# A change to a kernel

A Trainium2 kernel in raw Bass. Each change is traced through the code before it is run; then its result is given, and at the end why.

## The inputs

From the reference program:

~~~python
kernel_name = 'mk_decoder_preln_d2_seqx_r8_617a9c'
~~~

The reference program's inputs, by name, type and shape:

~~~text
x: float32 [8, 256, 128]
ctx_1024: float32 [8, 256, 128]
mask_SxS2_ik0: int32 [256, 256]
L0_attn_A_real: float32 [128]
L0_attn_A_imag: float32 [128]
L0_attn_B: float32 [128, 128]
L0_attn_C: float32 [128, 128]
L0_xattn_Wq: float32 [128, 128]
L0_xattn_bq: float32 [128]
L0_xattn_Wk: float32 [128, 128]
L0_xattn_bk: float32 [128]
L0_xattn_Wv: float32 [128, 128]
L0_xattn_bv: float32 [128]
L0_xattn_Wo: float32 [128, 128]
L0_xattn_bo: float32 [128]
L0_ffn_Wg: float32 [128, 128]
L0_ffn_bg: float32 [128]
L0_ffn_We: float32 [8, 128, 128]
L0_ffn_be: float32 [8, 128]
L1_attn_bv_q: float32 [128]
L1_attn_bv_k: float32 [128]
L1_attn_bv_v: float32 [128]
L1_xattn_Wq: float32 [128, 128]
L1_xattn_bq: float32 [128]
L1_xattn_Wk: float32 [128, 128]
L1_xattn_bk: float32 [128]
L1_xattn_Wv: float32 [128, 128]
L1_xattn_bv: float32 [128]
L1_xattn_Wo: float32 [128, 128]
L1_xattn_bo: float32 [128]
L1_ffn_Wg: float32 [8, 128]
L1_ffn_W1: float32 [8, 256, 128]
L1_ffn_W2: float32 [8, 128, 256]
L1_ffn_W3: float32 [8, 256, 128]
~~~

## The kernel

This version passes the check below. Parts that the changes do not touch are left out, as marked.

~~~python
from contextlib import ExitStack
import concourse.bass as bass
from concourse import mybir
ALU = mybir.AluOpType
ACT = mybir.ActivationFunctionType
AX = mybir.AxisListType
F32 = mybir.dt.float32
BF16 = mybir.dt.bfloat16
I32 = mybir.dt.int32
U32 = mybir.dt.uint32
P = 128
B, S, D = 8, 256, 128
NT = B * S // P
H, HD = 16, 8
E = 8
HID = 256
CAP = B * S // E
LANES = 4
ROUNDS = B // LANES
NLN = 6
SCALE = 1.0 / float(HD) ** 0.5
BIG = -1.0e30
DT = 0.01
SPLITS = 6
MROW = SPLITS * HD
KROWS = MROW + 3
NTILE = 16
NQUAD = 4
def decoder(nc, a, out):
    ctx = ExitStack()
    with ctx:
        def sb(name, shape, dt=F32):
            return ctx.enter_context(nc.sbuf_tensor(name, shape, dt))
        def sem(name):
            return ctx.enter_context(nc.semaphore(name))
        def lanes(name, shape, dt=F32):
            return [sb(f"{name}{p}", shape, dt) for p in range(LANES)]
        def bank(name):
            return ctx.enter_context(nc.psum_tensor(name, [P, 512], F32))
# ... lines 40 to 45 left out
        work_ps = lane_ps + quad_ps
        value_ps = st_ps + score_ps
        def out_ps(p):
            return lane_ps[p % 2] if p < LANES - 1 else score_ps[0]
# ... lines 50 to 61 left out
        WQ, WK, WV, WO, SB, SC = 0, 2, 4, 6, 8, 9
# ... lines 63 to 66 left out
        cols = sb("cols", [P, 12])
        CQ, CK, CAR, CAI, CSQ, CSK = 0, 2, 4, 5, 6, 7
# ... lines 69 to 82 left out
        sv = sb("sv", [P, 32])
        x_all = sb("x_all", [P, NT, D])
        z6 = sb("z6", [P, NT, D])
        nat = z6[:, 0:10, :]
        stat = lanes("stat", [P, 2, 6])
        mv = lanes("mv", [P, 2, 2])
        rstd = lanes("rstd", [P, 6])
        z = lanes("z", [P, 2, D])
        zT = lanes("zT", [P, S])
        probs_all = sb("probs_all", [P, 16, S])
        probs = [probs_all[:, 2 * i:2 * i + 2, :] for i in range(8)]
        zm = [probs_all[:, 0:E, :], probs_all[:, E:2 * E, :]]
        wa = [probs_all[:, 4 * p:4 * p + 2, :] for p in range(LANES)]
        ga = [probs_all[:, 4 * p + 2:4 * p + 4, :] for p in range(LANES)]
        ha = wa
        ytmp = lanes("ytmp", [P, S])
        parts = lanes("parts", [P, 3, S], BF16)
        rest = lanes("rest", [P, S])
# ... lines 101 to 144 left out
        U, M, F, DB = (uthr[:, i:i + 1] for i in range(4))
# ... lines 146 to 155 left out
        def dram(name, shape, dt):
            return nc.dram_tensor(name, shape, dt, kind="Internal").ap()
# ... lines 158 to 163 left out
        act_setup, dve_setup = sem("act_setup"), sem("dve_setup")
        setup_ps, setup_act, setup_dve = sem("setup_ps"), sem("setup_act"), sem("setup_dve")
        dve_chain = sem("dve_chain")
        tab_sq, tab_pow = sem("tab_sq"), sem("tab_pow")
        ctx_ld = [sem(f"ctx_ld{p}") for p in range(LANES)]
        ctxT_psum, ctxT_ready = sem("ctxT_psum"), sem("ctxT_ready")
        k_psum, k_split = sem("k_psum"), sem("k_split")
        v_psum, v_ready = sem("v_psum"), sem("v_ready")
        mv_psum, mv_ready = sem("mv_psum"), sem("mv_ready")
        k_stored = [sem(f"k_stored{p}") for p in range(LANES)]
        k_stacked = [sem(f"k_stacked{p}") for p in range(LANES)]
        ln_stats, ln_rstd, z_ready = sem("ln_stats"), sem("ln_rstd"), sem("z_ready")
        zT_psum, zT_ready = sem("zT_psum"), sem("zT_ready")
# ... lines 177 to 179 left out
        q_stored = [sem(f"q_stored{p}") for p in range(LANES)]
# ... lines 181 to 210 left out
        def nth(r, p, n=1, k=None):
            return (LANES * r + p) * n + (n if k is None else k)
        def nth_ln(r, i, p):
            return r * NLN * LANES + i * LANES + p + 1
        def nth_zp(r, i, p):
            return r * (NLN - 1) * LANES + i * LANES + p + 1
        def y_no(r, i, p):
            return (r * 5 + i) * LANES + p + 1
        def tile_no(r, l, p, u):
            return ((r * 2 + l) * LANES + p) * NTILE + u
        def wait(eng, s, v):
            if isinstance(v, int) and v <= 0:
                return
            eng.wait_ge(s, v)
        def head_at(h):
            return 64 * (h // 8), h % 8
        def xs(r, p):
            return x_all[:, bass.ds(2 * (LANES * r + p), 2), :] if not isinstance(r, int) else \
                x_all[:, 2 * (LANES * r + p):2 * (LANES * r + p) + 2, :]
        def z6s(r, p):
            t = 2 * (LANES * r + p)
            return z6[:, bass.ds(t, 2), :] if not isinstance(r, int) else z6[:, t:t + 2, :]
        def rounds(eng, body):
            body(0)
            for r in range(1, ROUNDS):
                body(r)
        turn = [([nat[:, i, :] for i in range(4 * j, 4 * j + 4)], wT[:, 4 * j:4 * j + 4, :]) for j in range(2)]
        turn.append(([nat[:, 8, :], nat[:, 9, :]], wT[:, 8:10, :]))
        for src, dst in ((w1n, w1T), (w3n, w3T)):
# ... lines 240 to 242 left out
        NSMALL = 3
        N_SMALL = 15 + 4 + 6 + 4
        POOL_SETUP = 34 + 7 * LANES
        NTURN = len(turn)
        @block.sync
        def _(sp):
# ... lines 249 to 272 left out
            K_PARTS, Q_PARTS = ((0, 0, 0), (1, 1), (2,)), ((0, 1, 2), (0, 1), (0,))
            def store_parts(p, scr, plan, s):
                slot = 0
                for run in plan:
                    n = len(run)
                    src = parts[p][:, run[0]:run[0] + 1, :].to_broadcast([P, n, S]) if run[0] == run[-1] else \
                        parts[p][:, 0:n, :]
                    sp.dma_start(scr[slot:slot + n].rearrange("s p n -> p s n"), src).then_inc(s, 16)
                    slot += n
            def load_stack(dst, scr, s):
                rows_ = scr.rearrange("s (d e t) n -> e (s d) t n", d=HD, e=2)
                for e in range(2):
                    sp.dma_start(dst[64 * e:64 * e + MROW, :, :], rows_[e]).then_inc(s, 16)
            def stack_q(r, l, p):
                sp.wait_ge(q_stored[p], 16 * 3 * (2 * r + l + 1))
                load_stack(qst[p], qscr[p], q_stacked[p])
            def body(r):
                for p in range(LANES):
                    if r > 0:
                        sp.wait_ge(y_psum, y_no(r - 1, 3, p))
                    sp.dma_start(ctx_in[p][:, :, :],
                                 a["ctx_1024"][LANES * r + p].rearrange("(t p) d -> p t d", p=P)).then_inc(ctx_ld[p], 16)
                for l in range(2):
                    for p in range(LANES):
                        sp.wait_ge(k_split, nth(r, p) + l * LANES + r * LANES)
                        store_parts(p, kscr[l][p], K_PARTS, k_stored[p])
                    for p in range(LANES):
                        sp.wait_ge(k_stored[p], 16 * 3 * (2 * r + l + 1))
                        load_stack(kst[l][p], kscr[l][p], k_stacked[p])
                for l in range(2):
                    for p in range(LANES):
                        sp.wait_ge(q_split, nth(r, p) + l * LANES + r * LANES)
                        store_parts(p, qscr[p], Q_PARTS, q_stored[p])
                        if p > 0:
                            stack_q(r, l, p - 1)
                    stack_q(r, l, LANES - 1)
                    for p in range(LANES):
                        sp.wait_ge(m_split, nth(r, p) + l * LANES + r * LANES)
                        sp.dma_start(mscr[p], mparts[p][:, :, :]).then_inc(m_stored[p], 16)
                        sp.wait_ge(m_stored[p], 16 * (2 * r + l + 1))
                        for e in range(2):
                            sp.dma_start(qst[p][64 * e + MROW:64 * e + KROWS, :, :],
                                         mscr[p][8 * e:8 * e + 8].rearrange("t j n -> j t n")).then_inc(m_stacked[p], 16)
# ... lines 316 to 323 left out
        def _(pool):
            n = [0]
            def step(ins):
                n[0] += 1
                ins.then_inc(pool_step, 1)
                pool.wait_ge(pool_step, n[0])
# ... lines 330 to 367 left out
                step(pool.memset(rstd[p][:, 4:6], -0.5))
            pool.memset(rdec[:, :], 1.0).then_inc(pool_const, 1)
            pool.wait_ge(tab_sq, 1)
            pool.tensor_tensor(sv[:, 12:13], sv[:, 10:11], sv[:, 11:12], ALU.pow).then_inc(tab_pow, 1)
            def norm(r, i, p):
                pool.wait_ge(ln_stats, nth_ln(r, i, p))
                step(pool.tensor_scalar(rstd[p][:, 0:2], mv[p][:, :, 1], 1e-5, None, ALU.add))
                pool.tensor_tensor(rstd[p][:, 2:4], rstd[p][:, 0:2], rstd[p][:, 4:6], ALU.pow).then_inc(ln_rstd, 1)
            def body(r):
                for i in range(NLN):
                    for p in range(LANES):
                        norm(r, i, p)
                    if i == 0:
                        for p in range(LANES):
                            pool.wait_ge(scan_done, nth(r, p))
                            pool.tensor_tensor(ha[p][:, 0, :], ga[p][:, 0, :], t1[:, :], ALU.mult)
                            pool.tensor_tensor(ha[p][:, 1, :], ga[p][:, 1, :], t2[:, :], ALU.mult).then_inc(h_ready, 1)
            rounds(pool, body)
            pool.wait_ge(rows_out, 32)
            for k in range(2 * E):
# ... lines 388 to 404 left out
        def _(act):
            def copy(o, i):
                return act.activation(o, i, ACT.Copy)
# ... lines 408 to 411 left out
            for i in range(0, NTURN, 2):
                act.wait_ge(setup_ps, i + 1)
                n = len(turn[i][0]) * P
                src, dst = banks[i % 6][:, 0:n].rearrange("p (k n) -> p k n", n=P), turn[i][1]
                if i == 0:
                    src = src.rearrange("p k (h d) -> p k h d", d=HD)
                    dst = dst.rearrange("p k (d h) -> p k h d", d=HD)
                copy(dst, src).then_inc(setup_act, 1)
            def zt(r, i, p):
                act.wait_ge(zT_psum, nth_zp(r, i, p))
                copy(zT[p][:, :], work_ps[p][:, 0:S]).then_inc(zT_ready, 1)
            def exps(r, l, p, v):
                n = tile_no(r, l, p, v)
                act.wait_ge(st_psum, n + 1)
                wait(act, pv_done, (n // 4 if isinstance(n, int) else quad_no(r, l, p, v // 4)) - 1)
                act.activation(probs[v % 8][:, :, :], st_ps[v % 2][:, :], ACT.Exp, scale=SCALE).then_inc(exp_done, 1)
            def quad_no(r, l, p, q):
                return ((r * 2 + l) * LANES + p) * NQUAD + q
            def evac(r, l, p, q):
                n = quad_no(r, l, p, q)
                act.wait_ge(pv_done, n + 1)
                wait(act, t_psum, n - 1)
                copy(oT[q % 2][:, :], quad_ps[q % 2][:, 0:S]).then_inc(o_evac, 1)
            def turned_out(r, l, p):
                act.wait_ge(attT_psum, r * 2 * LANES + l * LANES + p + 1)
                copy(attT[p], out_ps(p)[:, 0:S]).then_inc(attT_ready, 1)
            def body(r):
                for p in range(LANES):
                    act.wait_ge(ctxT_psum, nth(r, p))
                    copy(ctxT[p][:, :], work_ps[p][:, 0:S]).then_inc(ctxT_ready, 1)
                for l in range(2):
                    for p in range(LANES):
                        act.wait_ge(v_psum, r * 2 * LANES + l * LANES + p + 1)
                        copy(vx[l][p][:, :, :, 0:HD],
                             value_ps[p][:, 0:S].rearrange("p (t h d) -> p t h d", h=H, d=HD)).then_inc(v_ready, 1)
                for p in range(LANES):
                    act.wait_ge(mv_psum, nth(r, p))
                    copy(mvx[p][:, :, :, :], value_ps[p][:, 0:2 * H * 9]).then_inc(mv_ready, 1)
                for p in range(LANES):
                    zt(r, 0, p)
                for l in range(2):
                    if l == 1:
                        for p in range(LANES):
                            zt(r, 2, p)
                        for p in range(LANES):
                            act.wait_ge(lg_psum, nth(r, p))
                            copy(lexp[p][:, :, :], work_ps[p][:, S:2 * S]).then_inc(lg_copied, 1)
                        for p in range(LANES):
                            act.wait_ge(lg_max, nth(r, p))
                            for t in range(2):
                                ins = act.activation(th[p][:, P * t:P * t + P], lexp[p][:, t, :], ACT.Exp,
                                                     bias=lmax[p][:, 2 + t:3 + t], accum_out=lmax[p][:, 4 + t:5 + t])
                            ins.then_inc(lg_exp, 1)
                        for p in range(LANES):
                            act.wait_ge(hotT_psum, nth(r, p))
                            copy(hotT[p][:, :], work_ps[p][0:E, 0:S])
                            copy(hotTb[p][:, :], work_ps[p][0:E, 0:S]).then_inc(hotT_ready, 1)
                        for p in range(LANES):
                            act.wait_ge(zT_psum, nth_zp(r, 3, p))
                            act.activation(kb[p][:, :], work_ps[p][:, 0:S], ACT.Sign).then_inc(sign_ready, 1)
                        for p in range(LANES):
                            act.wait_ge(sg_psum, nth(r, p))
                            act.activation(th[p][:, :], work_ps[p][:, 0:384], ACT.Tanh,
                                           scale=2.0 / float(D) ** 0.5).then_inc(tanh_done, 1)
                    for p in range(LANES):
                        zt(r, 1 + 3 * l, p)
                    for p in range(LANES):
                        if l == 1:
                            act.wait_ge(m_neg, nth(r, p))
                            act.activation(emx[p][:, :, :], emx[p][:, :, :], ACT.Exp).then_inc(emx_ready, 1)
                        for q in range(NQUAD):
                            for i in range(4):
                                exps(r, l, p, 4 * q + i)
                            if q == 0 and p > 0:
                                turned_out(r, l, p - 1)
                            if q >= 1:
                                evac(r, l, p, q - 1)
                        evac(r, l, p, NQUAD - 1)
                    turned_out(r, l, LANES - 1)
            rounds(act, body)
            for j in range(4):
                act.wait_ge(zT6_psum, j + 1)
                copy(zT6[:, 4 * j:4 * j + 4, :], banks[j][:, :]).then_inc(zT6_ready, 1)
            act.wait_ge(nm_ready, 1)
            act.activation(ex[:, :], sc[:, :], ACT.Exp, bias=g[:, 2:3]).then_inc(gate_exp, 1)
            for e in range(E):
                act.wait_ge(xgT_psum, e + 1)
                copy(xgT[:, 2 * e:2 * e + 2, :], lane_ps[e % 2][:, 0:S]).then_inc(xgT_ready, 1)
                act.wait_ge(ws_psum, e + 1)
                act.activation(wslot[:, 2 * e:2 * e + 2], lane_ps[e % 2][:, S:S + 2], ACT.Exp,
                               bias=nm8[:, e:e + 1]).then_inc(wslot_ready, 1)
            for e in range(E):
                act.wait_ge(up_psum, e + 1)
# ... lines 505 to 508 left out
        def _(pe):
# ... lines 510 to 536 left out
            def quad_no(r, l, p, q):
                return ((r * 2 + l) * LANES + p) * NQUAD + q
            def zt(r, i, p):
                pe.wait_ge(z_ready, nth_ln(r, i, p))
                for t in range(2):
                    ins = tr(work_ps[p][:, P * t:P * t + P], z[p][:, t, :], ident[:, :])
                ins.then_inc(zT_psum, 1)
            def score_tile(r, l, p, u):
                n = tile_no(r, l, p, u)
                if u == 0:
                    pe.wait_ge(q_stacked[p], 16 * 2 * (2 * r + l + 1))
                    if l == 0:
                        pe.wait_ge(k_stacked[p], 16 * 4 * (r + 1))
                wait(pe, s_maxed, n - 1)
                qt, pair = u // 8, u % 8
                for i in range(2):
                    r0, t = head_at(2 * pair + i)
                    ins = mm(score_ps[u % 2][:, S * i:S * i + S], qst[p][r0:r0 + MROW, t, P * qt:P * qt + P],
                             kst[l][p][r0:r0 + MROW, t, :], start=True, stop=True)
                ins.then_inc(s_psum, 1)
            def st_tile(r, l, p, v):
                n = tile_no(r, l, p, v)
                if v == 0:
                    pe.wait_ge(m_stacked[p], 16 * 2 * (2 * r + l + 1))
                wait(pe, exp_done, n - 1)
                pair, kt = v // 2, v % 2
                if l == 1:
                    mm(st_ps[v % 2][:, :], identb[:, :], mbias[:, kt, :].unsqueeze(1).to_broadcast([P, 2, S]),
                       start=True, stop=False)
                for i in range(2):
                    r0, t = head_at(2 * pair + i)
                    ins = mm(st_ps[v % 2][:, S * i:S * i + S], kst[l][p][r0:r0 + KROWS, t, P * kt:P * kt + P],
                             qst[p][r0:r0 + KROWS, t, :], start=(l == 0), stop=(l == 0 or i == 1))
                ins.then_inc(st_psum, 1)
            def values(r, l, p, q):
                n = quad_no(r, l, p, q)
                pe.wait_ge(exp_done, 4 * n + 4)
                if p == 0 and q == 0:
                    pe.wait_ge(q_split, (2 * r + l) * LANES + LANES)
                wait(pe, norm_done, n - 1)
                for kt in range(2):
                    for j in range(4):
                        h = 4 * q + j
                        ins = mm(quad_ps[q % 2][32 * j:32 * j + 9, 0:S], vx[l][p][:, kt, h, :],
                                 probs[(4 * q + 2 * (j // 2) + kt) % 8][:, j % 2, :], start=(kt == 0), stop=(kt == 1),
                                 skip_group_check=True)
                ins.then_inc(pv_done, 1)
            def turn_out(r, l, p, q):
                n = quad_no(r, l, p, q)
                pe.wait_ge(o_evac, n + 1)
                for t in range(2):
                    ins = tr(quad_ps[q % 2][:, S + P * t:S + P * t + P], oT[q % 2][:, P * t:P * t + P], ident[:, :])
                ins.then_inc(t_psum, 1)
            def project(ps, lhs, w, brow, done):
                for t in range(2):
                    y = ps[:, S + P * t:S + P * t + P]
                    mm(y, ones[0:1, :], rows[0:1, brow, :], start=True, stop=False)
                    ins = mm(y, lhs[:, P * t:P * t + P], w, start=False, stop=True)
                ins.then_inc(done, 1)
            def body(r):
                for p in range(LANES):
                    wait(pe, z_ready, nth_ln(r - 1, NLN - 1, p) if not isinstance(r, int) or r > 0 else 0)
                    pe.wait_ge(ctx_ld[p], 16 * (r + 1))
                    for t in range(2):
                        ins = tr(work_ps[p][:, P * t:P * t + P], ctx_in[p][:, t, :], ident[:, :])
                    ins.then_inc(ctxT_psum, 1)
                for l in range(2):
                    for p in range(LANES):
                        if l == 0:
                            pe.wait_ge(ctxT_ready, nth(r, p))
                        else:
                            pe.wait_ge(k_split, r * 2 * LANES + p + 1)
                            pe.wait_ge(v_ready, r * 2 * LANES + p + 1)
                        mm(work_ps[p][:, S:2 * S], wT[:, WK + l, :], ctxT[p], start=True, stop=True).then_inc(k_psum, 1)
                        for t in range(2):
                            v = value_ps[p][:, P * t:P * t + P]
                            mm(v, ones[0:1, :], rows[0:1, l, :], start=True, stop=False)
                            ins = mm(v, ctxT[p][:, P * t:P * t + P], wT[:, WV + l, :], start=False, stop=True)
                        ins.then_inc(v_psum, 1)
                for p in range(LANES):
                    pe.wait_ge(v_ready, r * 2 * LANES + LANES + p + 1)
                    pe.wait_ge(k_split, r * 2 * LANES + LANES + p + 1)
                    for qt in range(2):
                        for kt in range(2):
                            ins = mm(value_ps[p][:, 144 * qt:144 * qt + 144].rearrange("p (h d) -> p h d", d=9),
                                     mbar[:, kt, P * qt:P * qt + P], vx[1][p][:, kt, :, 0:9], start=(kt == 0), stop=(kt == 1))
                    ins.then_inc(mv_psum, 1)
                for p in range(LANES):
                    pe.wait_ge(mv_ready, nth(r, p))
                    zt(r, 0, p)
                for p in range(LANES):
                    pe.wait_ge(zT_ready, nth_zt(r, 0, p))
                    mm(work_ps[p][:, S:2 * S], wT[:, SB, :], zT[p][:, :], start=True, stop=True).then_inc(w_psum, 1)
                for p in range(LANES):
                    pe.wait_ge(h_ready, nth(r, p))
                    for t in range(2):
                        for i in range(2):
                            ins = mm(work_ps[p][:, S + P * t:S + P * t + P], ha[p][:, i, P * t:P * t + P], wT[:, SC, :],
                                     start=(i == 0), stop=(i == 1))
                    ins.then_inc(y_psum, 1)
                for l in range(2):
                    if l == 1:
                        ffn(r)
                        sign_attention(r)
                    for p in range(LANES):
                        zt(r, 1 + 3 * l, p)
                    for p in range(LANES):
                        pe.wait_ge(zT_ready, nth_zt(r, 1 + 3 * l, p))
                        mm(work_ps[p][:, S:2 * S], wT[:, WQ + l, :], zT[p][:, :], start=True, stop=True).then_inc(q_psum, 1)
                    for u in range(NTILE):
                        score_tile(r, l, 0, u)
                    maxima(r, l, 0)
                    for p in range(LANES):
                        attend(r, l, p)
            def nth_zt(r, i, p):
                return r * (NLN - 2) * LANES + (i - (1 if i > 3 else 0)) * LANES + p + 1
            def maxima(r, l, p):
                pe.wait_ge(s_maxed, tile_no(r, l, p, NTILE - 1) + 1)
                for t in range(2):
                    ins = tr(lane_ps[p % 2][0:H, P * t:P * t + P], mx[p][:, t, :], ident[:, :])
                ins.then_inc(mT_psum, 1)
            def turn_attention(r, l, p):
                pe.wait_ge(norm_done, quad_no(r, l, p, NQUAD - 1) + 1)
                for t in range(2):
                    ins = tr(out_ps(p)[:, P * t:P * t + P], att[p][:, t, :], ident[:, :])
                ins.then_inc(attT_psum, 1)
            def project_attention(r, l, p):
                pe.wait_ge(attT_ready, r * 2 * LANES + l * LANES + p + 1)
                project(out_ps(p), attT[p], wT[:, WO + l, :], 2 + l, y_psum)
            def attend(r, l, p):
                for q in range(NQUAD):
                    for i in range(4):
                        st_tile(r, l, p, 4 * q + i)
                        if p + 1 < LANES:
                            score_tile(r, l, p + 1, 4 * q + i)
                    if q == 0 and p > 0:
                        turn_attention(r, l, p - 1)
                    if q >= 1:
                        values(r, l, p, q - 1)
                    if q == 1 and p > 0:
                        project_attention(r, l, p - 1)
                    if q >= 2:
                        turn_out(r, l, p, q - 2)
                if p + 1 < LANES:
                    maxima(r, l, p + 1)
                values(r, l, p, NQUAD - 1)
                turn_out(r, l, p, NQUAD - 2)
                turn_out(r, l, p, NQUAD - 1)
                if p == LANES - 1:
                    turn_attention(r, l, p)
                    project_attention(r, l, p)
# ... lines 688 to 710 left out
            def spread(r, p):
                pe.wait_ge(hotT_ready, nth(r, p))
                for e in range(E):
                    if p > 0 and e % 2 == 0:
                        pe.wait_ge(zm_ready, nth(r, p - 1, E // 2, e // 2 + 1))
                    ins = mm(banks[e // 2][:, S * (e % 2):S * (e % 2) + S], selb[:, e, :], hotTb[p],
                             start=True, stop=True)
                    if e % 2 == 1:
                        ins.then_inc(bc_psum, 1)
            def sign_attention(r):
                for p in range(LANES):
                    zt(r, 3, p)
                for p in range(LANES):
                    pe.wait_ge(qb_ready, nth(r, p))
                    mm(work_ps[p][:, 0:S], kb[p][:, 0:P], qb[p][:, :], start=True, stop=True)
                    mm(work_ps[p][:, S:S + P], kb[p][:, P:S], qb[p][:, P:S], start=True, stop=True).then_inc(sg_psum, 1)
                for p in range(LANES):
                    pe.wait_ge(aw_ready, nth(r, p))
                    mm(work_ps[p][:, S:S + P], aw[p][:, 0:P], z[p][:, 0, :], start=True, stop=True)
                    mm(work_ps[p][:, S + P:2 * S], aw[p][:, P:S], z[p][:, 0, :], start=True, stop=False)
                    mm(work_ps[p][:, S + P:2 * S], aw[p][:, S:384], z[p][:, 1, :], start=False, stop=True).then_inc(y_psum, 1)
# ... lines 732 to 765 left out
            def down(e):
                pe.wait_ge(hT_ready, e + 1)
                if e >= 2:
                    pe.wait_ge(y_ready, e - 1)
                for i in range(2):
                    for t in range(2):
                        ins = mm(quad_ps[e % 2][:, P * i:P * i + P], hT[e % 2][:, t, P * i:P * i + P],
                                 w2T[:, 2 * e + t, :], start=(t == 0), stop=(t == 1))
                ins.then_inc(down_psum, 1)
# ... lines 775 to 801 left out
        def _(dve):
            n = [0]
            def link(ins):
                n[0] += 1
                ins.then_inc(dve_chain, 1)
                dve.wait_ge(dve_chain, n[0])
# ... lines 808 to 872 left out
            dve.wait_ge(dve_setup, 2)
            dve.wait_ge(ld_x, 16)
            def quad_no(r, l, p, q):
                return ((r * 2 + l) * LANES + p) * NQUAD + q
            def norm_stats(r, i, p):
                x = xs(r, p)
                dve.bn_stats(stat[p][:, 0, :], x[:, 0, :])
                link(dve.bn_stats(stat[p][:, 1, :], x[:, 1, :]))
                dve.bn_aggr(mv[p][:, 0, :], stat[p][:, 0, :])
                dve.bn_aggr(mv[p][:, 1, :], stat[p][:, 1, :]).then_inc(ln_stats, 1)
            def norm_apply(r, i, p):
                x = xs(r, p)
                o = z6s(r, p) if i == NLN - 1 else z[p]
                dve.wait_ge(ln_rstd, nth_ln(r, i, p))
                for t in range(2):
                    ins = ts(o[:, t, :], x[:, t, :], mv[p][:, t, 0:1], rstd[p][:, 2 + t:3 + t], ALU.subtract, ALU.mult)
                ins.then_inc(z_ready, 1)
            def residual(r, i, p, ps):
                dve.wait_ge(y_psum, y_no(r, i, p))
                link(tt(xs(r, p), xs(r, p), ps[:, S:2 * S].rearrange("p (t d) -> p t d", t=2), ALU.add))
            def split(p, src, bias, done):
                link(ts(parts[p][:, 0, :], src, bias, None, ALU.add))
                link(stt(rest[p][:, :], src, bias, parts[p][:, 0, :], ALU.add, ALU.subtract))
                link(dve.tensor_copy(parts[p][:, 1, :], rest[p][:, :]))
                tt(parts[p][:, 2, :], rest[p][:, :], parts[p][:, 1, :], ALU.subtract).then_inc(done, 1)
            def maximum(r, l, p, u):
                k = tile_no(r, l, p, u)
                qt, pair = u // 8, u % 8
                dve.wait_ge(s_psum, k + 1)
                s2 = score_ps[u % 2][:, :].rearrange("p (i k) -> p i k", i=2)
                if l == 0:
                    dve.tensor_reduce(mx[p][:, qt, 2 * pair:2 * pair + 2], s2, AX.X, ALU.max).then_inc(s_maxed, 1)
                else:
                    for i in range(2):
                        h = 2 * pair + i
                        ins = dve.tensor_tensor_reduce(junk[p][u % 2][:, i, :], s2[:, i, :], mask[:, qt, :], 1.0, -3.0e38,
                                                       ALU.mult, ALU.max, mx[p][:, qt, h:h + 1])
                    ins.then_inc(s_maxed, 1)
            def split_max(r, l, p):
                if l == 1:
                    dve.wait_ge(s_maxed, tile_no(r, l, p, NTILE - 1) + 1)
                    ts(emx[p][:, :, :], mx[p][:, :, :], -SCALE, -1.0e-9, ALU.mult, ALU.min).then_inc(m_neg, 1)
                dve.wait_ge(mT_psum, r * 2 * LANES + l * LANES + p + 1)
                src = lane_ps[p % 2][0:H, 0:S]
                link(ts(mparts[p][:, 0, :], src, -1.0, None, ALU.mult))
                link(stt(mrest[p][:, :], src, -1.0, mparts[p][:, 0, :], ALU.mult, ALU.subtract))
                link(dve.tensor_copy(mparts[p][:, 1, :], mrest[p][:, :]))
                tt(mparts[p][:, 2, :], mrest[p][:, :], mparts[p][:, 1, :], ALU.subtract).then_inc(m_split, 1)
            def normalise(r, l, p, q):
                k = quad_no(r, l, p, q)
                dve.wait_ge(t_psum, k + 1)
                wait(dve, norm_done, k - 1)
                onum, orec = onums[q % 2], orecs[q % 2]
                t4 = quad_ps[q % 2][:, S:2 * S].rearrange("p (t j c) -> p t j c", t=2, j=4)
                num, den = t4[:, :, :, 0:HD], t4[:, :, :, HD]
                if l == 1:
                    dve.wait_ge(emx_ready, nth(r, p))
                    link(tt(onum[:, :, :, :], mvx[p][:, :, 4 * q:4 * q + 4, :],
                            emx[p][:, :, 4 * q:4 * q + 4].unsqueeze(3).to_broadcast([P, 2, 4, 9]), ALU.mult))
                    link(tt(onum[:, :, :, :], t4[:, :, :, 0:9], onum[:, :, :, :], ALU.add))
                    num, den = onum[:, :, :, 0:HD], onum[:, :, :, HD]
                link(dve.reciprocal(orec[:, :, :], den))
                tt(att[p][:, :, 32 * q:32 * q + 32].rearrange("p t (j d) -> p t j d", d=HD), num,
                   orec[:, :, :].unsqueeze(3).to_broadcast([P, 2, 4, HD]), ALU.mult).then_inc(norm_done, 1)
            def attention(r, l):
                for p in range(LANES):
                    if l == 0:
                        dve.wait_ge(k_stored[p], 16 * 3 * (2 * r + 2))
                    else:
                        dve.wait_ge(q_stored[p], 16 * 3 * (2 * r + 1))
                    dve.wait_ge(q_psum, r * 2 * LANES + l * LANES + p + 1)
                    split(p, work_ps[p][:, S:2 * S], cols[:, CQ + l:CQ + l + 1], q_split)
                for u in range(NTILE):
                    maximum(r, l, 0, u)
                split_max(r, l, 0)
                for p in range(LANES - 1):
                    if p > 0:
                        normalise(r, l, p - 1, 2)
                        normalise(r, l, p - 1, 3)
                    for q in range(NQUAD):
                        for i in range(4):
                            maximum(r, l, p + 1, 4 * q + i)
                        if q == 2 and p > 0:
                            residual(r, 1 + 3 * l, p - 1, out_ps(p - 1))
                        if q >= 2:
                            normalise(r, l, p, q - 2)
                    split_max(r, l, p + 1)
                last, ln = LANES - 1, 2 + 3 * l
                normalise(r, l, last - 1, 2)
                normalise(r, l, last - 1, 3)
                residual(r, 1 + 3 * l, last - 1, out_ps(last - 1))
                normalise(r, l, last, 0)
                norm_stats(r, ln, 0)
                norm_stats(r, ln, 1)
                normalise(r, l, last, 1)
                norm_apply(r, ln, 0)
                norm_stats(r, ln, 2)
                normalise(r, l, last, 2)
                norm_apply(r, ln, 1)
                norm_apply(r, ln, 2)
                normalise(r, l, last, 3)
                residual(r, 1 + 3 * l, last, out_ps(last))
                norm_stats(r, ln, last)
                norm_apply(r, ln, last)
            def hashed_ffn(r):
                for p in range(LANES):
                    lg = lexp[p]
                    dve.wait_ge(lg_copied, nth(r, p))
                    link(dve.tensor_reduce(lmax[p][:, 0:2], lg[:, :, :], AX.X, ALU.max))
                    ts(lmax[p][:, 2:4], lmax[p][:, 0:2], -1.0, None, ALU.mult).then_inc(lg_max, 1)
                    for t in range(2):
                        ins = stt(rest[p][:, P * t:P * t + P], lg[:, t, :], lmax[p][:, t:t + 1], iota_rev[:, :],
                                  ALU.is_ge, ALU.mult)
                    link(ins)
                    link(dve.tensor_reduce(stat[p][:, 0, 0:2], rest[p][:, :].rearrange("p (t d) -> p t d", t=2),
                                           AX.X, ALU.max))
                    for t in range(2):
                        ins = ts(ytmp[p][:, P * t:P * t + P], iota_rev[:, :], stat[p][:, 0, t:t + 1], None, ALU.is_equal)
                    link(ins)
                    dve.tensor_reduce(hot[p][:, :, :], ytmp[p][:, :].rearrange("p (t g e) -> p t e g", t=2, e=E),
                                      AX.X, ALU.max).then_inc(hot_ready, 1)
                def select(p):
                    dve.wait_ge(lg_exp, nth(r, p))
                    dve.reciprocal(lmax[p][:, 6:8], lmax[p][:, 4:6])
                    for j in range(E // 2):
                        dve.wait_ge(bc_psum, nth(r, p, E // 2, j + 1))
                        if j == 0 and p >= 2:
                            dve.wait_ge(y_psum, y_no(r, 2, p - 2))
                        tt(zm[p % 2][:, 2 * j:2 * j + 2, :], zT[p][:, :].unsqueeze(1).to_broadcast([P, 2, S]),
                           banks[j][:, :].rearrange("p (i k) -> p i k", i=2), ALU.mult).then_inc(zm_ready, 1)
                def finish(p):
                    dve.wait_ge(y_psum, y_no(r, 2, p))
                    for t in range(2):
                        ins = ts(ytmp[p][:, P * t:P * t + P], work_ps[p][:, S + P * t:S + P * t + P], 0.0,
                                 lmax[p][:, 6 + t:7 + t], ALU.max, ALU.mult)
                    link(ins)
                    link(tt(xs(r, p), xs(r, p), ytmp[p][:, :].rearrange("p (t d) -> p t d", t=2), ALU.add))
                    norm_stats(r, 3, p)
                for p in range(LANES):
                    select(p)
                    if p > 0:
                        finish(p - 1)
                finish(LANES - 1)
            def sign_attention(r):
                for p in range(LANES):
                    norm_apply(r, 3, p)
                for p in range(LANES):
                    dve.wait_ge(sign_ready, nth(r, p))
                    ts(qb[p][:, :], kb[p][:, :], sgn[:, 2:3], None, ALU.mult).then_inc(qb_ready, 1)
                for p in range(LANES):
                    dve.wait_ge(tanh_done, nth(r, p))
                    stt(aw[p][:, :], th[p][:, :], 1.0, halfmask[:, :], ALU.add, ALU.mult).then_inc(aw_ready, 1)
                for p in range(LANES):
                    dve.wait_ge(y_psum, y_no(r, 3, p))
                    link(tt(ytmp[p][:, :].rearrange("p (t d) -> p t d", t=2),
                            work_ps[p][:, S:2 * S].rearrange("p (t d) -> p t d", t=2),
                            svb[:, :].unsqueeze(1).to_broadcast([P, 2, P]), ALU.mult))
                    link(tt(xs(r, p), xs(r, p), ytmp[p][:, :].rearrange("p (t d) -> p t d", t=2), ALU.add))
                    norm_stats(r, 4, p)
                for p in range(LANES):
                    norm_apply(r, 4, p)
            def body(r):
                for p in range(LANES):
                    norm_stats(r, 0, p)
                for l in range(2):
                    for p in range(LANES):
                        dve.wait_ge(k_psum, r * 2 * LANES + l * LANES + p + 1)
                        if l == 0:
                            wait(dve, q_stored[p], 16 * 3 * 2 * r)
                        else:
                            dve.wait_ge(k_stored[p], 16 * 3 * (2 * r + 1))
                        split(p, work_ps[p][:, S:2 * S], cols[:, CK + l:CK + l + 1], k_split)
                    if l == 0:
                        for p in range(LANES):
                            norm_apply(r, 0, p)
                for p in range(LANES):
                    dve.wait_ge(w_psum, nth(r, p))
                    tt(wa[p][:, 0, :], work_ps[p][:, S:2 * S], er[:, :], ALU.mult)
                    link(tt(wa[p][:, 1, :], work_ps[p][:, S:2 * S], esin[:, :], ALU.mult))
                    for i in range(2):
                        ins = dve.tensor_tensor_scan(ga[p][:, i, :], rdec[:, :], wa[p][:, i, :], 0.0, ALU.mult, ALU.add)
                    ins.then_inc(scan_done, 1)
                for p in range(LANES):
                    residual(r, 0, p, work_ps[p])
                    norm_stats(r, 1, p)
                for p in range(LANES):
                    norm_apply(r, 1, p)
                attention(r, 0)
                hashed_ffn(r)
                sign_attention(r)
                attention(r, 1)
            rounds(dve, body)
            dve.wait_ge(gate_psum, 1)
# ... lines 1066 to 1069 left out
            ts(m8[0:1, P:2 * P].rearrange("p (c e) -> p c e", e=E), m8[0:1, 0:E].unsqueeze(1).to_broadcast([1, NT, E]),
               -1.0, None, ALU.mult).then_inc(m8_ready, 1)
            dve.wait_ge(mbc_psum, 1)
            dve.tensor_copy(nm8[:, :], t_ps[:, 136:136 + E])
            dve.tensor_copy(g[:, 2:3], t_ps[:, 128:129]).then_inc(nm_ready, 1)
            room = float(CAP) - 0.5
            def count(b, thr):
                ts(eq[:, :], sc[:, :], thr, None, ALU.is_ge, ALU.add, accum_out=cntb[:, 0:1]).then_inc(cnt_ready, 1)
                dve.wait_ge(tot_psum, 32 - b)
# ... lines 1079 to 1124 left out
            def weigh(e):
                dve.wait_ge(down_psum, e + 1)
                dve.wait_ge(wslot_ready, e + 1)
                if e >= 2:
                    dve.wait_ge(scattered[0], 16 * (e - 1))
                    dve.wait_ge(scattered[1], 16 * (e - 1))
                for i in range(2):
                    ins = ts(ysc[e % 2][:, i, :], quad_ps[e % 2][:, P * i:P * i + P],
                             wslot[:, 2 * e + i:2 * e + i + 1], rs8[:, e:e + 1], ALU.mult, ALU.mult)
                ins.then_inc(y_ready, 1)
# ... lines 1135 to 1142 left out
_INS = ["x", "ctx_1024", "mask_SxS2_ik0", "L0_attn_A_real", "L0_attn_A_imag", "L0_attn_B", "L0_attn_C",
# ... lines 1144 to 1147 left out
def kernel(**inputs):
# ... lines 1149 to 1154 left out
    for name in _INS:
        arr = _np.ascontiguousarray(inputs[name])
        arrays[f"in_{name}"] = arr
        aps[name] = nc.dram_tensor(f"in_{name}", arr.shape, _mybir.dt.from_np(arr.dtype), kind="ExternalInput").ap()
    out = nc.dram_tensor("out", (B, S, D), F32, kind="ExternalOutput").ap()
# ... lines 1160 to 1163 left out
~~~

## The check

Each version is built for the chip and then run in the instruction-level simulator with its race detector on. The run must end, and the outputs must be finite and agree with the reference within bounds. A version can fail by a data race, a semaphore race, a deadlock, NaN or inf, wrong values, a read of memory that it has not written, or a refusal by the build. The simulator fills memory that was never written with NaN and refuses most reads of bytes that still belong to an earlier tile.

## Change 1, to the kernel above

~~~diff
--- before.py
+++ after.py
@@ -86,7 +86,7 @@
         nat = z6[:, 0:10, :]
         stat = lanes("stat", [P, 2, 6])
         mv = lanes("mv", [P, 2, 2])
-        rstd = lanes("rstd", [P, 6])
+        rstd = lanes("rstd", [P, 8])
         z = lanes("z", [P, 2, D])
         zT = lanes("zT", [P, S])
         probs_all = sb("probs_all", [P, 16, S])
@@ -167,7 +167,8 @@
         tab_sq, tab_pow = sem("tab_sq"), sem("tab_pow")
         ctx_ld = [sem(f"ctx_ld{p}") for p in range(LANES)]
         ctxT_psum, ctxT_ready = sem("ctxT_psum"), sem("ctxT_ready")
-        k_psum, k_split = sem("k_psum"), sem("k_split")
+        k_raw = sem("k_raw")
+        k_psum, k_split = sem("k_psum"), [sem(f"k_split{l}") for l in range(2)]
         v_psum, v_ready = sem("v_psum"), sem("v_ready")
         mv_psum, mv_ready = sem("mv_psum"), sem("mv_ready")
         k_stored = [sem(f"k_stored{p}") for p in range(LANES)]
@@ -222,6 +223,7 @@
             if isinstance(v, int) and v <= 0:
                 return
             eng.wait_ge(s, v)
+        AHEAD = ((0, 6), (6, 11), (11, 16), (16, 16))
         def head_at(h):
             return 64 * (h // 8), h % 8
         def xs(r, p):
@@ -294,7 +296,7 @@
                                  a["ctx_1024"][LANES * r + p].rearrange("(t p) d -> p t d", p=P)).then_inc(ctx_ld[p], 16)
                 for l in range(2):
                     for p in range(LANES):
-                        sp.wait_ge(k_split, nth(r, p) + l * LANES + r * LANES)
+                        sp.wait_ge(k_split[l], nth(r, p))
                         store_parts(p, kscr[l][p], K_PARTS, k_stored[p])
                     for p in range(LANES):
                         sp.wait_ge(k_stored[p], 16 * 3 * (2 * r + l + 1))
@@ -371,13 +373,29 @@
             pool.tensor_tensor(sv[:, 12:13], sv[:, 10:11], sv[:, 11:12], ALU.pow).then_inc(tab_pow, 1)
             def norm(r, i, p):
                 pool.wait_ge(ln_stats, nth_ln(r, i, p))
+                pool.tensor_scalar(rstd[p][:, 6:8], mv[p][:, :, 0], -1.0, None, ALU.mult)
                 step(pool.tensor_scalar(rstd[p][:, 0:2], mv[p][:, :, 1], 1e-5, None, ALU.add))
-                pool.tensor_tensor(rstd[p][:, 2:4], rstd[p][:, 0:2], rstd[p][:, 4:6], ALU.pow).then_inc(ln_rstd, 1)
+                ins = pool.tensor_tensor(rstd[p][:, 2:4], rstd[p][:, 0:2], rstd[p][:, 4:6], ALU.pow)
+                if i != 3:
+                    step(ins)
+                    ins = pool.tensor_tensor(rstd[p][:, 6:8], rstd[p][:, 6:8], rstd[p][:, 2:4], ALU.mult)
+                ins.then_inc(ln_rstd, 1)
+            def split(r, p):
+                pool.wait_ge(k_raw, nth(r, p))
+                if r > 0:
+                    pool.wait_ge(q_stored[p], 16 * 3 * 2 * r)
+                src = ytmp[p][:, :]
+                step(pool.tensor_copy(parts[p][:, 0, :], src))
+                step(pool.tensor_tensor(rest[p][:, :], src, parts[p][:, 0, :], ALU.subtract))
+                step(pool.tensor_copy(parts[p][:, 1, :], rest[p][:, :]))
+                pool.tensor_tensor(parts[p][:, 2, :], rest[p][:, :], parts[p][:, 1, :], ALU.subtract).then_inc(k_split[0], 1)
             def body(r):
                 for i in range(NLN):
                     for p in range(LANES):
                         norm(r, i, p)
                     if i == 0:
+                        for p in range(LANES):
+                            split(r, p)
                         for p in range(LANES):
                             pool.wait_ge(scan_done, nth(r, p))
                             pool.tensor_tensor(ha[p][:, 0, :], ga[p][:, 0, :], t1[:, :], ALU.mult)
@@ -417,6 +435,13 @@
                     src = src.rearrange("p k (h d) -> p k h d", d=HD)
                     dst = dst.rearrange("p k (d h) -> p k h d", d=HD)
                 copy(dst, src).then_inc(setup_act, 1)
+            def norm_apply(r, i, p):
+                o = z6s(r, p) if i == NLN - 1 else z[p]
+                act.wait_ge(ln_rstd, nth_ln(r, i, p))
+                for t in range(2):
+                    ins = act.activation(o[:, t, :], xs(r, p)[:, t, :], ACT.Identity, bias=rstd[p][:, 6 + t:7 + t],
+                                         scale=rstd[p][:, 2 + t:3 + t])
+                ins.then_inc(z_ready, 1)
             def zt(r, i, p):
                 act.wait_ge(zT_psum, nth_zp(r, i, p))
                 copy(zT[p][:, :], work_ps[p][:, 0:S]).then_inc(zT_ready, 1)
@@ -439,8 +464,14 @@
                 for p in range(LANES):
                     act.wait_ge(ctxT_psum, nth(r, p))
                     copy(ctxT[p][:, :], work_ps[p][:, 0:S]).then_inc(ctxT_ready, 1)
+                for p in range(LANES):
+                    norm_apply(r, 0, p)
                 for l in range(2):
                     for p in range(LANES):
+                        if l == 0:
+                            act.wait_ge(k_psum, 2 * r * LANES + p + 1)
+                            act.activation(ytmp[p][:, :], work_ps[p][:, S:2 * S], ACT.Identity,
+                                           bias=cols[:, CK:CK + 1]).then_inc(k_raw, 1)
                         act.wait_ge(v_psum, r * 2 * LANES + l * LANES + p + 1)
                         copy(vx[l][p][:, :, :, 0:HD],
                              value_ps[p][:, 0:S].rearrange("p (t h d) -> p t h d", h=H, d=HD)).then_inc(v_ready, 1)
@@ -474,6 +505,8 @@
                             act.activation(th[p][:, :], work_ps[p][:, 0:384], ACT.Tanh,
                                            scale=2.0 / float(D) ** 0.5).then_inc(tanh_done, 1)
                     for p in range(LANES):
+                        norm_apply(r, 1 + 3 * l, p)
+                    for p in range(LANES):
                         zt(r, 1 + 3 * l, p)
                     for p in range(LANES):
                         if l == 1:
@@ -486,8 +519,12 @@
                                 turned_out(r, l, p - 1)
                             if q >= 1:
                                 evac(r, l, p, q - 1)
+                        if p == LANES - 1:
+                            for pp in range(LANES - 1):
+                                norm_apply(r, 2 + 3 * l, pp)
                         evac(r, l, p, NQUAD - 1)
                     turned_out(r, l, LANES - 1)
+                    norm_apply(r, 2 + 3 * l, LANES - 1)
             rounds(act, body)
             for j in range(4):
                 act.wait_ge(zT6_psum, j + 1)
@@ -605,7 +642,7 @@
                         if l == 0:
                             pe.wait_ge(ctxT_ready, nth(r, p))
                         else:
-                            pe.wait_ge(k_split, r * 2 * LANES + p + 1)
+                            pe.wait_ge(k_raw, nth(r, p))
                             pe.wait_ge(v_ready, r * 2 * LANES + p + 1)
                         mm(work_ps[p][:, S:2 * S], wT[:, WK + l, :], ctxT[p], start=True, stop=True).then_inc(k_psum, 1)
                         for t in range(2):
@@ -615,7 +652,7 @@
                         ins.then_inc(v_psum, 1)
                 for p in range(LANES):
                     pe.wait_ge(v_ready, r * 2 * LANES + LANES + p + 1)
-                    pe.wait_ge(k_split, r * 2 * LANES + LANES + p + 1)
+                    pe.wait_ge(k_split[1], nth(r, p))
                     for qt in range(2):
                         for kt in range(2):
                             ins = mm(value_ps[p][:, 144 * qt:144 * qt + 144].rearrange("p (h d) -> p h d", d=9),
@@ -665,10 +702,14 @@
                 project(out_ps(p), attT[p], wT[:, WO + l, :], 2 + l, y_psum)
             def attend(r, l, p):
                 for q in range(NQUAD):
+                    u, end = AHEAD[q]
                     for i in range(4):
                         st_tile(r, l, p, 4 * q + i)
-                        if p + 1 < LANES:
-                            score_tile(r, l, p + 1, 4 * q + i)
+                        while p + 1 < LANES and u < end - (3 - i) * (end - AHEAD[q][0]) // 4:
+                            score_tile(r, l, p + 1, u)
+                            u += 1
+                    if q == 2 and p + 1 < LANES:
+                        maxima(r, l, p + 1)
                     if q == 0 and p > 0:
                         turn_attention(r, l, p - 1)
                     if q >= 1:
@@ -677,8 +718,6 @@
                         project_attention(r, l, p - 1)
                     if q >= 2:
                         turn_out(r, l, p, q - 2)
-                if p + 1 < LANES:
-                    maxima(r, l, p + 1)
                 values(r, l, p, NQUAD - 1)
                 turn_out(r, l, p, NQUAD - 2)
                 turn_out(r, l, p, NQUAD - 1)
@@ -882,10 +921,9 @@
                 dve.bn_aggr(mv[p][:, 1, :], stat[p][:, 1, :]).then_inc(ln_stats, 1)
             def norm_apply(r, i, p):
                 x = xs(r, p)
-                o = z6s(r, p) if i == NLN - 1 else z[p]
                 dve.wait_ge(ln_rstd, nth_ln(r, i, p))
                 for t in range(2):
-                    ins = ts(o[:, t, :], x[:, t, :], mv[p][:, t, 0:1], rstd[p][:, 2 + t:3 + t], ALU.subtract, ALU.mult)
+                    ins = ts(z[p][:, t, :], x[:, t, :], mv[p][:, t, 0:1], rstd[p][:, 2 + t:3 + t], ALU.subtract, ALU.mult)
                 ins.then_inc(z_ready, 1)
             def residual(r, i, p, ps):
                 dve.wait_ge(y_psum, y_no(r, i, p))
@@ -950,13 +988,14 @@
                         normalise(r, l, p - 1, 2)
                         normalise(r, l, p - 1, 3)
                     for q in range(NQUAD):
-                        for i in range(4):
-                            maximum(r, l, p + 1, 4 * q + i)
                         if q == 2 and p > 0:
                             residual(r, 1 + 3 * l, p - 1, out_ps(p - 1))
+                        for u in range(*AHEAD[q]):
+                            maximum(r, l, p + 1, u)
+                        if q == 2:
+                            split_max(r, l, p + 1)
                         if q >= 2:
                             normalise(r, l, p, q - 2)
-                    split_max(r, l, p + 1)
                 last, ln = LANES - 1, 2 + 3 * l
                 normalise(r, l, last - 1, 2)
                 normalise(r, l, last - 1, 3)
@@ -965,15 +1004,11 @@
                 norm_stats(r, ln, 0)
                 norm_stats(r, ln, 1)
                 normalise(r, l, last, 1)
-                norm_apply(r, ln, 0)
                 norm_stats(r, ln, 2)
                 normalise(r, l, last, 2)
-                norm_apply(r, ln, 1)
-                norm_apply(r, ln, 2)
                 normalise(r, l, last, 3)
                 residual(r, 1 + 3 * l, last, out_ps(last))
                 norm_stats(r, ln, last)
-                norm_apply(r, ln, last)
             def hashed_ffn(r):
                 for p in range(LANES):
                     lg = lexp[p]
@@ -1029,22 +1064,13 @@
                             svb[:, :].unsqueeze(1).to_broadcast([P, 2, P]), ALU.mult))
                     link(tt(xs(r, p), xs(r, p), ytmp[p][:, :].rearrange("p (t d) -> p t d", t=2), ALU.add))
                     norm_stats(r, 4, p)
-                for p in range(LANES):
-                    norm_apply(r, 4, p)
             def body(r):
                 for p in range(LANES):
                     norm_stats(r, 0, p)
-                for l in range(2):
-                    for p in range(LANES):
-                        dve.wait_ge(k_psum, r * 2 * LANES + l * LANES + p + 1)
-                        if l == 0:
-                            wait(dve, q_stored[p], 16 * 3 * 2 * r)
-                        else:
-                            dve.wait_ge(k_stored[p], 16 * 3 * (2 * r + 1))
-                        split(p, work_ps[p][:, S:2 * S], cols[:, CK + l:CK + l + 1], k_split)
-                    if l == 0:
-                        for p in range(LANES):
-                            norm_apply(r, 0, p)
+                for p in range(LANES):
+                    dve.wait_ge(k_psum, r * 2 * LANES + LANES + p + 1)
+                    dve.wait_ge(k_stored[p], 16 * 3 * (2 * r + 1))
+                    split(p, work_ps[p][:, S:2 * S], cols[:, CK + 1:CK + 2], k_split[1])
                 for p in range(LANES):
                     dve.wait_ge(w_psum, nth(r, p))
                     tt(wa[p][:, 0, :], work_ps[p][:, S:2 * S], er[:, :], ALU.mult)
@@ -1055,8 +1081,6 @@
                 for p in range(LANES):
                     residual(r, 0, p, work_ps[p])
                     norm_stats(r, 1, p)
-                for p in range(LANES):
-                    norm_apply(r, 1, p)
                 attention(r, 0)
                 hashed_ffn(r)
                 sign_attention(r)
~~~

### Trace

1. The hunks in order.
- `rstd` grows from 6 to 8 columns per lane.
- `k_raw` is new, and `k_split` becomes two semaphores; `AHEAD` is new.
- SP waits `k_split[l]` at `nth(r, p)`.
- Pool `norm` writes `rstd[p][:, 6:8]` (minus the mean, then times rstd unless i is 3). Pool gains `split`, using `ytmp`, `rest` and `parts`.
- ACT gains `norm_apply` for i = 0, 1, 2, 4, 5, and the `k_raw` evacuation into `ytmp`.
- PE waits `k_raw` and `k_split[1]`, spreads score tiles by `AHEAD`, and issues `maxima` at q == 2.
- DVE loses every `norm_apply` except i = 3 and loses the l = 0 key split. Its `residual` moves before the maxima, and `split_max` moves to q == 2.

2. Space and operands. `rstd` adds 8 bytes per partition in each of 4 lanes. ACT takes scale and bias as [P, 1] SBUF operands, which the engine allows. Pool's `split` reads `ytmp`, which is SBUF, so the GpSimd ban on PSUM is kept. `cols` is now read by ACT; the setup waits of ACT are partly left out, so its ordering after the load cannot be settled here.

3. Does Pool's unstepped write of `rstd[p][:, 6:8]` precede its reuse? The next two instructions are stepped. Each Q7 core works through its share of instructions in order and a completion needs all cores, so waiting on the second covers the first. The last multiply also waits for the `pow` through `step(ins)`. Closed.

4. Key path. ACT waits `k_psum` at 2·r·4 + p + 1, writes `ytmp[p]`, and increments `k_raw`. Trips r=0,p=0; r=0,p=3; r=1,p=3 want 1, 4 and 12 on `k_psum`, and Pool wants 1, 4 and 8 on `k_raw`. In round 1 the PE reaches that matmul only after `ctxT_ready`, behind `z_ready` of (0,5,p), behind DVE's last statistics; DVE's earlier `ytmp` uses are over. Pool waits `q_stored[p]` at 96 in round 1 before touching `parts`, and that store follows DVE's query split; `rest`, like `ytmp`, is free behind DVE's last statistics. DVE's l=1 split waits `k_stored[p]` at 48 or 144, which follows `k_split[0]`. Closed.

5. PSUM on that path. PE's l=1 write into `work_ps[p][:, S:2 * S]` waits `k_raw` at `nth(r, p)`, so ACT's read has ended. The later `zt(r, 0, p)` follows the PE wait on `k_split[1]`, so DVE's read has ended too. Closed.

6. Can two engines make `z_ready` ambiguous? DVE adds only for i=3, after `finish(3)`, whose `y_psum` depends on the i=2 zT of all lanes and so on ACT's four increments. ACT's i=4 waits `ln_rstd`, which follows `y_psum` of i=3; PE issued all four `zt(r, 3, p)` before that and had waited for all four DVE increments. The counts 12, 16, 20 are met in sequence in round 0. Closed.

7. `AHEAD` by hand. For q=0 the limits are 2, 3, 5, 6. For q=1 the span is 5, giving 8, 9, 10, 11; for q=2, 13, 14, 15, 16; for q=3 no tile remains. All 16 are issued before `maxima`. DVE runs 0–5, 6–10, 11–15 in the same order.

8. Does the earlier `maxima` hit a bank in use? For p=1 it writes `lane_ps[0]`, the bank holding lane 0's projection. `project_attention` was issued at q==1, and DVE now reads it in `residual` before tiles 11 to 15. PE's `maxima` waits for tile 15's `s_maxed`, hence after that read. This reorder closes the bank question.

9. Cyclic waits? ACT asks for i=2/5 of lanes 0 to 2 before the last `evac`. DVE's `norm_stats(r, ln, 2)` needs only `normalise(last, 1)`, supplied by the earlier `evac` and `turn_out` of quad 1. Pool takes these norms in order. No cycle appears.

10. The removed `norm_apply` calls carried `dve.wait_ge(ln_rstd, ...)`. What kept `mv[p]` from being rewritten while Pool reads it? Within a round, each next `norm_stats` for a lane follows a `y_psum` that depends on the normalised z, so on Pool's finished norm. That covers 0→1, 1→2, 2→3 and 4→5; for 3→4 DVE still waits in its own `norm_apply`.

11. The round boundary. For lanes 0 to 2 at i=5, ACT's applications precede the last `evac`, which feeds `t_psum` and DVE's `normalise(last, 3)`; these lanes are ordered. For lane 3, the end of `attention(0, 1)` is `residual`, `norm_stats(r, ln, last)`, and nothing more. `body(1)` then starts with `norm_stats(r, 0, p)` for p = 0 to 3, reading another part of `x_all` with no external wait.

12. In numbers: `norm_stats(0, 5, 3)` raises `ln_stats` to 24. Pool's `norm(0, 5, 3)` waits for 24 and then reads `mv[3][:, :, 0]` and `mv[3][:, :, 1]`. DVE meanwhile runs `norm_stats(1, 0, 0)` to `(1, 0, 3)`; each `link` waits only `dve_chain`, DVE's own count. The fourth one's `bn_aggr(mv[3]...)` rewrites the bytes Pool reads. No wait by DVE follows Pool's read: the old `norm_apply(r, ln, last)` wait on `ln_rstd` at 24 is gone, and no printed line replaces it. The engines run independently, as the Trainium skill's architecture page states, so a read and a write of `mv[3]` stand unordered.

13. The same gap reaches `rstd[3]`. Pool's `norm(1, 0, 3)` waits only `ln_stats` at 28 and rewrites columns 2:4 and 6:8, while ACT's `norm_apply(0, 5, 3)` may still be reading them. Pool has no wait on `z_ready` there.

14. Weighing. The key path, banks, counts and tile order close. The lane-3 rewrite of `mv[3]` across the boundary of round 0 and round 1 is unordered on every schedule, and the `rstd[3]` overlap follows it. A race detector should report it before any value comparison matters; the forecast is a data race, with the unseen load of `cols` as a minor second doubt.

Verdict before the run: it fails with a data race (chance of passing: 4 in 100).

### Result

The version failed with a data race.

~~~text
RaceCondition: Single-core race (core 0)
WRITE(mv3) without proper synchronization with prior op READ(mv3) which is Pool instruction #183, but this WRITE is only synchronized with Pool instructions through #182.
Prior Instruction I-771 :  PL TensorScalarPtr wait:S[ln_stats]>=24 out=[dt.float32@rstd3_set+6:[[8, 128], [1, 2]]] in=[dt.float32@mv3_set:[[4, 128], [2, 2]], -1] op0=AluOpType.mult reverse0=False op1=AluOpType.bypass reverse1=False apply_transpose=False is_tensor_scalar_addr=False is_scalar_tensor_tensor=False is_tensor_tensor_scan=False negate_second_output=False 
Current Instruction I-8083 : DVE BNStatsAggregate wait:S[dve_chain]>=268 out=[dt.float32@mv3_set:[[4, 128], [1, 2]]] in=[dt.float32@stat3_set:[[12, 128], [1, 6]]] 
~~~

## Trying a fix

Steps 12 and 13 found this: I-8083 rewrites `mv3` at `dve_chain` 268 while Pool #183 (I-771, `ln_stats` 24) reads it. Removing `norm_apply(r, ln, last)` set it off. DVE needs a previous-round `z_ready` wait, which orders Pool's `mv` read and ACT's `rstd` read together.

~~~diff
--- before.py
+++ after.py
@@ -1067,4 +1067,5 @@
             def body(r):
                 for p in range(LANES):
+                    wait(dve, z_ready, nth_ln(r - 1, NLN - 1, p))
                     norm_stats(r, 0, p)
                 for p in range(LANES):
~~~

In round 0 the arguments are -2 to 0, which `wait` skips; in round 1 they are 21 to 24. ACT's 24th increment follows Pool's norm and its own `rstd` reads, and Pool's next `ln_stats` wait inherits that order. ACT reaches it with no DVE work of round 1, and later increments come from ACT in order or from DVE itself behind this wait, so neither a deadlock nor a semaphore race is expected. A second fault in left-out lines is the remaining doubt. Chance of passing: 85 in 100.

The patched version passed the check.

The pass confirms that DVE's wait on `z_ready` removes the reported race; the patched version was not run on a chip. It cures the fault: both Pool's reads of `mv[3]` and ACT's reads of `rstd[3]` end before round 1 rewrites them. Lanes 0 to 2 were ordered already, so their three waits add nothing needed. The try miscounted round 0: `nth_ln(-1, 5, p)` gives -3 to 0, not -2 to 0, and `wait` skips all four. The increment it calls ACT's 24th is the one that brings `z_ready` to 24; DVE makes four of those 24, for i = 3. DVE's statistics for lane 3 can no longer overlap ACT's last application. The `rstd` side was not tested alone.

## Why change 1 failed

Engines run in parallel unless a semaphore orders them, and unsynchronised access to the same memory is a real hazard: the rule comes from the Trainium skill's architecture page, and the message applies it. In the passing kernel, DVE's own `norm_apply(r, ln, last)` ordered the rewrite, because Pool raised the `ln_rstd` count it waited for only after reading `mv`. The chip is exposed too; whether values are spoiled depends on timing (not run).

The trace in hindsight. Steps 11 and 12 decided it. The message names their pair, and its bound agrees with step 11's account of lanes 0 to 2. The second hazard, in step 13, has no run naming it; it follows from the code. The patched version lacks it, because `ln_stats` reaches 28 only after DVE has seen `z_ready` at 24. Step 3 says that the next two instructions are stepped, which is false for i = 3: there the `pow` carries only the `ln_rstd` increment. Its conclusion holds, because the stepped `tensor_scalar` after the write already covers it. Step 2 left the ordering of `cols` open, as it rested on left-out lines; the patched version's pass settles it for the simulator only. The same pass supports the closures of steps 4 to 9, again for the simulator only.

To carry over. When a consumer moves to another engine, list each wait that left with it and ask which later accesses it ordered, on the old engine and on engines that wait for the old engine. In this kernel the one left bare was the last lane at the round boundary, where no other dependency returned in time.
